# A change to a kernel

A Trainium2 kernel in raw Bass. Each change is traced through the code before it is run; then its result is given, and at the end why.

## The inputs

From the reference program:

~~~python
kernel_name = 'mk_dlrm_tower_d1_rec_r8_f5af3c'
~~~

The reference program's inputs, by name, type and shape:

~~~text
dense_ctx: float32 [2048, 16]
ids: int32 [2048, 27]
tbl_0: float32 [1000, 128]
tbl_1: float32 [1250, 128]
tbl_2: float32 [1000, 128]
tbl_3: float32 [1000, 128]
tbl_4: float32 [1250, 128]
tbl_5: float32 [1250, 128]
tbl_6: float32 [125000, 128]
tbl_7: float32 [12500, 128]
tbl_8: float32 [1250, 128]
tbl_9: float32 [12500, 128]
tbl_10: float32 [1250, 128]
tbl_11: float32 [1250, 128]
tbl_12: float32 [1250, 128]
tbl_13: float32 [1250, 128]
tbl_14: float32 [1250, 128]
tbl_15: float32 [12500, 128]
tbl_16: float32 [1000, 128]
tbl_17: float32 [12500, 128]
tbl_18: float32 [1000, 128]
tbl_19: float32 [12500, 128]
tbl_20: float32 [1000, 128]
tbl_21: float32 [1250, 128]
tbl_22: float32 [12500, 128]
tbl_23: float32 [1000, 128]
tbl_24: float32 [1000, 128]
tbl_25: float32 [1000, 128]
tbl_26: float32 [1000, 128]
W_top1: float32 [367, 512]
b_top1: float32 [512]
W_top2: float32 [512, 256]
b_top2: float32 [256]
W_top3: float32 [256, 1]
~~~

## The kernel

This version passes the check below.

~~~python
from contextlib import ExitStack
import numpy as np
import concourse.bass as bass
from concourse import mybir
F32 = mybir.dt.float32
BF16 = mybir.dt.bfloat16
F16 = mybir.dt.float16
I32 = mybir.dt.int32
ALU = mybir.AluOpType
ACT = mybir.ActivationFunctionType
P = 128
B, NF, D, CTX = 2048, 27, 128, 16
H1, H2 = 512, 256
TILES = 2
PAIRS = B // (TILES * P)
W = TILES * P
SIZES = [1000, 1250, 1000, 1000, 1250, 1250, 125000, 12500, 1250, 12500, 1250, 1250, 1250, 1250,
         1250, 12500, 1000, 12500, 1000, 12500, 1000, 1250, 12500, 1000, 1000, 1000, 1000]
MM_ROWS, CH = 1000, 8
MP = MM_ROWS // CH
NM = 8
MM_TABLES = [f for f in range(NF) if SIZES[f] == MM_ROWS][:NM]
GATHERED = [f for f in range(NF) if f not in MM_TABLES]
NG = len(GATHERED)
SLOTS = GATHERED + MM_TABLES
PARTS = 3
LOOK = NM // 2
TR = [range(a, min(a + 4, NG)) for a in range(0, NG, 4)]
NT = len(TR)
EMB_JOBS = LOOK + TILES * NT
Q, G = 4, 32
GS = 8
STEPS = G // GS
SHIFTS, RUN = NF // 2, 9
PAIRS_CH = SHIFTS * RUN
KCH = NF // RUN
CTX_CH = [P - PAIRS_CH, CTX - (P - PAIRS_CH), 0]
K1 = [PAIRS_CH + n for n in CTX_CH]
JEXT = NF + SHIFTS
SLOT = 32
MLP_JOBS = 6
BANKS = 2
N1, N2 = H1 // P, H2 // P
def first_layer_rows():
    rows = np.zeros((P, KCH), np.int32)
    for c in range(KCH):
        for s in range(1, SHIFTS + 1):
            for r in range(RUN):
                i = c * RUN + r
                a, b = sorted((SLOTS[i], SLOTS[(i + s) % NF]))
                rows[(s - 1) * RUN + r, c] = b * (b - 1) // 2 + a
        for k in range(CTX_CH[c]):
            rows[PAIRS_CH + k, c] = NF * (NF - 1) // 2 + sum(CTX_CH[:c]) + k
    return rows
def dlrm_tower(nc, ids, ids_mm, w1_rows, ident_in, dense_ctx, tables, W1, b1, W2, b2, W3, out):
    with ExitStack() as ctx:
        def sb(name, shape, dt):
            return ctx.enter_context(nc.sbuf_tensor(name, shape, dt))
        def ps(name, shape):
            return ctx.enter_context(nc.psum_tensor(name, shape, F32))
        def sem(name):
            return ctx.enter_context(nc.semaphore(name))
        ident = sb("ident", [P, P], F32)
        row_of = sb("row_of", [P, CH], F32)
        row_of_i = sb("row_of_i", [P, CH], I32)
        w1_idx = sb("w1_idx", [P, KCH], I32)
        w1_sb = sb("w1_sb", [P, KCH, H1], F32)
        w2_sb = sb("w2_sb", [P, N1, H2], F32)
        w3_sb = sb("w3_sb", [P, N2], F32)
        b1_sb = sb("b1_sb", [P, N1], F32)
        b2_sb = sb("b2_sb", [P, N2], F32)
        parts = sb("parts", [P, NM, PARTS, CH * D], BF16)
        stage = sb("stage", [P, 2, CH * D], F32)
        rest = sb("rest", [P, 2, CH * D], F32)
        idx = sb("idx", [P, TILES, NF], I32)
        rows = sb("rows", [P, TILES, NG, D], F32)
        ids_b = sb("ids_b", [P, NM, W], I32)
        ids_h = sb("ids_h", [P, NM, W], F16)
        onehot = sb("onehot", [P, NM, CH, W], BF16)
        embT = sb("embT", [P, TILES, P, SLOT], F32)
        blocks = sb("blocks", [P, TILES, NF, G], F32)
        turned = sb("turned", [P, TILES, JEXT * 32], F32)
        z = sb("z", [P, TILES, KCH, P], F32)
        zT = sb("zT", [P, KCH, W], F32)
        h1 = sb("h1", [P, N1, W], F32)
        h2 = sb("h2", [P, N2, W], F32)
        y = sb("y", [1, B], F32)
        emb_ps = [ps(f"emb_ps{k}", [P, 512]) for k in range(2)]
        gram_ps = [ps(f"gram_ps{k}", [P, 2, 512]) for k in range(2)]
        mlp_ps = [ps(f"mlp_ps{k}", [P, 512]) for k in range(2)]
        s_const = sem("s_const")
        s_w1idx = sem("s_w1idx")
        s_w1 = sem("s_w1")
        s_stage = [sem(f"s_stage{k}") for k in range(2)]
        s_part0 = sem("s_part0")
        s_rest = sem("s_rest")
        s_part1 = sem("s_part1")
        s_part2 = sem("s_part2")
        s_rowi = sem("s_rowi")
        s_row = sem("s_row")
        s_pad = sem("s_pad")
        s_idx = [sem(f"s_idx{t}") for t in range(TILES)]
        s_idsb = sem("s_idsb")
        s_ctx = sem("s_ctx")
        s_rows = [[sem(f"s_rows{t}_{k}") for k in range(NT)] for t in range(TILES)]
        pool_waited = sem("pool_waited")
        s_ids = sem("s_ids")
        s_onehot = sem("s_onehot")
        emb_filled = sem("emb_filled")
        emb_moved = sem("emb_moved")
        gram_filled = sem("gram_filled")
        gram_dve = sem("gram_dve")
        gram_act = sem("gram_act")
        s_turned = sem("s_turned")
        s_ext = sem("s_ext")
        s_z = sem("s_z")
        mlp_filled = sem("mlp_filled")
        mlp_moved = sem("mlp_moved")
        s_out = sem("s_out")
        def past(eng, s, value):
            if not (isinstance(value, int) and value <= 0):
                eng.wait_ge(s, value)
        def sweep(eng, body):
            body(0, True, False)
            with eng.Fori(1, PAIRS - 1) as p:
                body(p, False, False)
            body(PAIRS - 1, False, True)
        def sb_view(tile, first, dims, start=0, count=P):
            full = tile[:]
            pitch = full.ap[0][0]
            return bass.AP(full.tensor, start * pitch + first, [[pitch, count], *dims])
        block = ctx.enter_context(nc.Block())
        @block.sync
        def _(sp):
            def load_ids(p):
                src = ids_mm[:, bass.ts(p, W)]
                sp.dma_start(ids_b[:], src.partition_broadcast(P)).then_inc(s_idsb, 16)
            def load_idx(p, t):
                sp.dma_start(idx[:, t, :], ids[bass.ts(p * TILES + t, P), :]).then_inc(s_idx[t], 16)
            def load_table(k):
                src = tables[MM_TABLES[k]].rearrange("(p c) d -> p (c d)", c=CH)
                sp.dma_start(stage[0:MP, k % 2, :], src).then_inc(s_stage[k % 2], 16)
            def store_y(p):
                sp.dma_start(out[bass.ts(p, W), :].rearrange("n o -> o n"), y[:, bass.ts(p, W)]).then_inc(s_out, 16)
            load_idx(0, 0)
            load_idx(0, 1)
            load_ids(0)
            load_table(0)
            load_table(1)
            sp.dma_start(ident[:], ident_in).then_inc(s_const, 16)
            sp.dma_start(w1_idx[:], w1_rows).then_inc(s_w1idx, 16)
            sp.dma_start(w2_sb[:], W2.rearrange("(k p) n -> p k n", p=P)).then_inc(s_const, 16)
            with nc.allow_non_contiguous_dma(reason="short vectors, once"):
                sp.dma_start(w3_sb[:], W3.rearrange("(k p) n -> p (k n)", p=P)).then_inc(s_const, 16)
                sp.dma_start(b1_sb[:], b1.rearrange("(k p) -> p k", p=P)).then_inc(s_const, 16)
                sp.dma_start(b2_sb[:], b2.rearrange("(k p) -> p k", p=P)).then_inc(s_const, 16)
            for k in range(2, NM):
                sp.wait_ge(s_rest, k - 1)
                sp.wait_ge(s_part0, k - 1)
                load_table(k)
            def body(p, first, last):
                if first:
                    sp.wait_ge(s_pad, 2)
                past(sp, mlp_filled, (p - 1) * MLP_JOBS + TILES)
                src = dense_ctx[bass.ts(p, W), :].rearrange("(t p) c -> p t c", p=P)
                for c in range(KCH):
                    if CTX_CH[c]:
                        at = sum(CTX_CH[:c])
                        sp.dma_start(z[:, :, c, PAIRS_CH:PAIRS_CH + CTX_CH[c]], src[:, :, at:at + CTX_CH[c]]
                                     ).then_inc(s_ctx, 16)
                if not last:
                    sp.wait_ge(s_ids, p + 1)
                    load_ids(p + 1)
                    for t in range(TILES):
                        sp.wait_ge(emb_filled, p * EMB_JOBS + LOOK + (t + 1) * NT)
                        load_idx(p + 1, t)
                if not first:
                    sp.wait_ge(mlp_moved, BANKS + p * MLP_JOBS)
                    store_y(p - 1)
            sweep(sp, body)
            sp.wait_ge(mlp_moved, BANKS + PAIRS * MLP_JOBS)
            store_y(PAIRS - 1)
            sp.wait_ge(s_out, PAIRS * 16)
        @block.gpsimd
        def _(pool):
            pool.iota(row_of_i[:], [[1, CH]], base=0, channel_multiplier=CH).then_inc(s_rowi, 1)
            def load_w1():
                pool.wait_ge(s_w1idx, 16)
                for c in range(KCH):
                    n = K1[c]
                    pool.indirect_dma_start(w1_sb[0:n, c, :], None, W1,
                                            bass.IndirectOffsetOnAxis(w1_idx[0:n, c:c + 1], 0)
                                            ).then_inc(s_w1, 16)
            def body(p, first, last):
                for t in range(TILES):
                    pool.wait_ge(s_idx[t], (p + 1) * 16)
                    for k in range(NT):
                        past(pool, emb_filled, (p - 1) * EMB_JOBS + LOOK + t * NT + k + 1)
                        pool.sem_inc(pool_waited, 1)
                        for n in TR[k]:
                            f = GATHERED[n]
                            pool.indirect_dma_start(rows[:, t, n, :], None, tables[f],
                                                    bass.IndirectOffsetOnAxis(idx[:, t, f:f + 1], 0)
                                                    ).then_inc(s_rows[t][k], 16)
                if first:
                    load_w1()
            sweep(pool, body)
        @block.scalar
        def _(act):
            def split_first(k):
                act.wait_ge(s_stage[k % 2], 16 * (k // 2 + 1))
                nc.scalar.activation(parts[0:MP, k, 0, :], stage[0:MP, k % 2, :], ACT.Copy).then_inc(s_part0, 1)
            def split_second(k):
                act.wait_ge(s_rest, k + 1)
                nc.scalar.activation(parts[0:MP, k, 1, :], rest[0:MP, k % 2, :], ACT.Copy).then_inc(s_part1, 1)
            def move_lookup(p, k):
                job = p * EMB_JOBS + k
                act.wait_ge(emb_filled, job + 1)
                dst = sb_view(embT, NG + 2 * k, [[1, 2], [SLOT, W]])
                src = emb_ps[k % 2][:].rearrange("d (f b) -> d f b", f=2)
                nc.scalar.activation(dst, src, ACT.Copy).then_inc(emb_moved, 1)
            def move_rows(p, t, k):
                n = len(TR[k])
                job = LOOK + t * NT + k
                act.wait_ge(emb_filled, p * EMB_JOBS + job + 1)
                dst = sb_view(embT, t * P * SLOT + TR[k][0], [[1, n], [SLOT, P]])
                src = emb_ps[job % 2][:, 0:n * P].rearrange("d (f b) -> d f b", f=n)
                nc.scalar.activation(dst, src, ACT.Copy).then_inc(emb_moved, 1)
            def move_z(p, t):
                act.wait_ge(mlp_filled, p * MLP_JOBS + t + 1)
                nc.scalar.activation(zT[:, :, t * P:(t + 1) * P],
                                     mlp_ps[t][:, 0:KCH * P].rearrange("k (c b) -> k c b", c=KCH),
                                     ACT.Copy).then_inc(mlp_moved, 1)
            def bias_relu(dst, bias, p, job, ns):
                act.wait_ge(mlp_filled, p * MLP_JOBS + job + 1)
                for m, n in enumerate(ns):
                    last = nc.scalar.activation(dst[:, n, :], mlp_ps[job % 2][:, m * W:(m + 1) * W], ACT.Relu,
                                                bias=bias[:, n:n + 1])
                last.then_inc(mlp_moved, 1)
            def move_y(p):
                act.wait_ge(mlp_filled, (p + 1) * MLP_JOBS)
                nc.scalar.activation(y[:, bass.ts(p, W)], mlp_ps[1][0:1, 0:W], ACT.Copy).then_inc(mlp_moved, 1)
            def keep_blocks(p, t, s):
                step = t * STEPS + s
                act.wait_ge(gram_filled, p * TILES * STEPS + step + 1)
                past(act, s_turned, (p - 1) * TILES + t + 1)
                for q in range(Q):
                    src = gram_ps[1][q * 32:(q + 1) * 32, :, 0:4 * Q * NF].rearrange(
                        "i h (g c) -> i h g c", g=4)[:, :, :, q * NF:(q + 1) * NF]
                    dst = sb_view(blocks, t * NF * G + GS * s, [[4, 2], [1, 4], [G, NF]], q * 32, 32)
                    last = nc.scalar.activation(dst, src, ACT.Copy)
                last.then_inc(gram_act, 1)
            def layers(p, step):
                if step == 0:
                    move_z(p, 0)
                    move_z(p, 1)
                elif step == 1:
                    act.wait_ge(s_const, 16 * 5)
                    bias_relu(h1, b1_sb, p, 2, (0, 1))
                    bias_relu(h1, b1_sb, p, 3, (2, 3))
                elif step == 2:
                    bias_relu(h2, b2_sb, p, 4, (0, 1))
                else:
                    move_y(p)
            act.sem_inc(mlp_moved, BANKS)
            split_first(0)
            for k in range(NM):
                if k + 1 < NM:
                    split_first(k + 1)
                split_second(k)
                if k >= 5 and k % 2:
                    move_lookup(0, (k - 5) // 2)
            def body(p, first, last):
                for k in range(LOOK):
                    if not first:
                        layers(p - 1, k)
                    if not (first and k <= (NM - 6) // 2):
                        move_lookup(p, k)
                for t in range(TILES):
                    for k in range(NT):
                        move_rows(p, t, k)
                    for s in range(1, STEPS, 2):
                        keep_blocks(p, t, s)
            sweep(act, body)
            for k in range(LOOK):
                layers(PAIRS - 1, k)
        @block.vector
        def _(dve):
            def split_rest(k):
                dve.wait_ge(s_stage[k % 2], 16 * (k // 2 + 1))
                dve.wait_ge(s_part0, k + 1)
                if k >= 2:
                    dve.wait_ge(s_part2, k - 1)
                    dve.wait_ge(s_part1, k - 1)
                nc.vector.tensor_tensor(rest[0:MP, k % 2, :], stage[0:MP, k % 2, :], parts[0:MP, k, 0, :],
                                        ALU.subtract).then_inc(s_rest, 1)
            def split_third(k):
                dve.wait_ge(s_part1, k + 1)
                dve.wait_ge(s_rest, k + 1)
                nc.vector.tensor_tensor(parts[0:MP, k, 2, :], rest[0:MP, k % 2, :], parts[0:MP, k, 1, :],
                                        ALU.subtract).then_inc(s_part2, 1)
            def convert_ids(p):
                dve.wait_ge(s_idsb, (p + 1) * 16)
                nc.vector.tensor_copy(ids_h[:], ids_b[:]).then_inc(s_ids, 1)
                dve.wait_ge(s_ids, p + 1)
            def make_onehot(p, k):
                past(dve, emb_filled, (p - 1) * EMB_JOBS + k // 2 + 1)
                for c in range(CH):
                    last = nc.vector.tensor_scalar(onehot[:, k, c, :], ids_h[:, k, :], row_of[:, c:c + 1], None,
                                                   ALU.is_equal)
                last.then_inc(s_onehot, 1)
            def keep_blocks(p, t, s):
                step = t * STEPS + s
                dve.wait_ge(gram_filled, p * TILES * STEPS + step + 1)
                for q in range(Q):
                    src = gram_ps[0][q * 32:(q + 1) * 32, :, 0:4 * Q * NF].rearrange(
                        "i h (g c) -> i h g c", g=4)[:, :, :, q * NF:(q + 1) * NF]
                    dst = sb_view(blocks, t * NF * G + GS * s, [[4, 2], [1, 4], [G, NF]], q * 32, 32)
                    last = nc.vector.tensor_copy(dst, src)
                last.then_inc(gram_dve, 1)
            def turn(p, t):
                dve.wait_ge(gram_dve, (p * TILES + t + 1) * (STEPS // 2))
                dve.wait_ge(gram_act, (p * TILES + t + 1) * (STEPS // 2))
                past(dve, s_z, (p - 1) * TILES + t + 1)
                nc.vector.transpose(turned[:, t, 0:NF * G], blocks[:, t, :, :].rearrange("p j g -> p (j g)")
                                    ).then_inc(s_turned, 1)
                dve.wait_ge(s_turned, p * TILES + t + 1)
                nc.vector.tensor_copy(turned[:, t, NF * 32:], turned[:, t, 0:SHIFTS * 32]).then_inc(s_ext, 1)
                dve.wait_ge(s_ext, p * TILES + t + 1)
                past(dve, mlp_filled, (p - 1) * MLP_JOBS + t + 1)
                src = sb_view(turned, t * JEXT * 32 + 32, [[33 * RUN, KCH], [32, SHIFTS], [33, RUN]])
                dst = z[:, t, :, 0:PAIRS_CH].rearrange("b c (s r) -> b c s r", r=RUN)
                nc.vector.tensor_copy(dst, src).then_inc(s_z, 1)
            dve.memset(embT[:, :, :, NF:], 0.0).then_inc(s_pad, 1)
            dve.memset(z[:, :, 1:, PAIRS_CH:], 0.0).then_inc(s_pad, 1)
            dve.wait_ge(s_rowi, 1)
            nc.vector.tensor_copy(row_of[:], row_of_i[:]).then_inc(s_row, 1)
            convert_ids(0)
            dve.wait_ge(s_row, 1)
            split_rest(0)
            for k in range(NM):
                if k + 1 < NM:
                    split_rest(k + 1)
                split_third(k)
                make_onehot(0, k)
            def body(p, first, last):
                for t in range(TILES):
                    for s in range(0, STEPS, 2):
                        keep_blocks(p, t, s)
                    turn(p, t)
                    if t == 0 and not last:
                        convert_ids(p + 1)
                        for k in range(NM):
                            make_onehot(p + 1, k)
            sweep(dve, body)
        @block.tensor
        def _(pe):
            def lookup(p, k):
                past(pe, emb_moved, p * EMB_JOBS + k - 1)
                for m in range(2):
                    f = 2 * k + m
                    pe.wait_ge(s_onehot, p * NM + f + 1)
                    if isinstance(p, int) and p == 0:
                        pe.wait_ge(s_part2, f + 1)
                        pe.wait_ge(s_part1, f + 1)
                    for c in range(CH):
                        for part in range(PARTS):
                            last = nc.tensor.matmul(emb_ps[k % 2][:, m * W:(m + 1) * W],
                                                    parts[0:MP, f, part, c * D:(c + 1) * D],
                                                    onehot[0:MP, f, c, :],
                                                    start=(c == 0 and part == 0),
                                                    stop=(c == CH - 1 and part == PARTS - 1))
                last.then_inc(emb_filled, 1)
            def transpose_rows(p, t, k):
                job = LOOK + t * NT + k
                past(pe, emb_moved, p * EMB_JOBS + job - 1)
                pe.wait_ge(s_rows[t][k], (p + 1) * 16 * len(TR[k]))
                for m, n in enumerate(TR[k]):
                    last = nc.tensor.transpose(emb_ps[job % 2][:, m * P:(m + 1) * P], rows[:, t, n, :], ident[:])
                last.then_inc(emb_filled, 1)
            def gram(p, t, s):
                step = t * STEPS + s
                past(pe, (gram_dve, gram_act)[s % 2], p * (TILES * STEPS // 2) + step // 2)
                for g in range(GS):
                    four = embT[:, t, (GS * s + g) * Q:(GS * s + g + 1) * Q, :]
                    last = nc.tensor.matmul(gram_ps[s % 2][:, g // 4, (g % 4) * Q * NF:(g % 4 + 1) * Q * NF],
                                            four.rearrange("d q f -> d (q f)"), four[:, :, 0:NF],
                                            start=True, stop=True)
                last.then_inc(gram_filled, 1)
            def transpose_z(p, t):
                pe.wait_ge(s_z, p * TILES + t + 1)
                pe.wait_ge(s_ctx, (p + 1) * 16 * sum(n > 0 for n in CTX_CH))
                pe.wait_ge(mlp_moved, p * MLP_JOBS + t + 1)
                for c in range(KCH):
                    last = nc.tensor.transpose(mlp_ps[t][:, c * P:(c + 1) * P], z[:, t, c, :], ident[:])
                last.then_inc(mlp_filled, 1)
            def layers(p, step):
                base = p * MLP_JOBS
                if step == 0:
                    transpose_z(p, 0)
                    transpose_z(p, 1)
                elif step == 1:
                    pe.wait_ge(s_w1, 16 * KCH)
                    pe.wait_ge(s_const, 16 * 5)
                    for job in (2, 3):
                        pe.wait_ge(mlp_moved, BANKS + base + 2)
                        for m in range(2):
                            n = 2 * (job - 2) + m
                            for c in range(KCH):
                                last = nc.tensor.matmul(mlp_ps[job % 2][:, m * W:(m + 1) * W],
                                                        w1_sb[0:K1[c], c, n * P:(n + 1) * P], zT[0:K1[c], c, :],
                                                        start=(c == 0), stop=(c == KCH - 1))
                        last.then_inc(mlp_filled, 1)
                elif step == 2:
                    pe.wait_ge(mlp_moved, BANKS + base + 4)
                    for m in range(N2):
                        for n in range(N1):
                            last = nc.tensor.matmul(mlp_ps[0][:, m * W:(m + 1) * W],
                                                    w2_sb[:, n, m * P:(m + 1) * P], h1[:, n, :],
                                                    start=(n == 0), stop=(n == N1 - 1))
                    last.then_inc(mlp_filled, 1)
                else:
                    pe.wait_ge(mlp_moved, BANKS + base + 5)
                    for m in range(N2):
                        last = nc.tensor.matmul(mlp_ps[1][0:1, 0:W], w3_sb[:, m:m + 1], h2[:, m, :],
                                                start=(m == 0), stop=(m == N2 - 1))
                    last.then_inc(mlp_filled, 1)
            pe.wait_ge(s_const, 16 * 5)
            pe.wait_ge(s_pad, 1)
            def body(p, first, last):
                for k in range(LOOK):
                    if not first:
                        layers(p - 1, k)
                    lookup(p, k)
                for t in range(TILES):
                    for k in range(NT):
                        transpose_rows(p, t, k)
                    pe.wait_ge(emb_moved, p * EMB_JOBS + LOOK + (t + 1) * NT)
                    for s in range(STEPS):
                        gram(p, t, s)
            sweep(pe, body)
            for k in range(LOOK):
                layers(PAIRS - 1, k)
def kernel(**inputs):
    import concourse.bacc as bacc
    from concourse.bass_utils import run_bass_kernel_spmd
    nc = bacc.Bacc("TRN2", target_bir_lowering=False, num_devices=1)
    arrays = {}
    def give(name, a):
        a = np.ascontiguousarray(a)
        arrays[name] = a
        return nc.dram_tensor(name, a.shape, mybir.dt.from_np(a.dtype), kind="ExternalInput").ap()
    ids_in = np.asarray(inputs["ids"]).reshape(B // P, Q, G, NF).transpose(0, 2, 1, 3).reshape(B, NF)
    ids = give("in_ids", ids_in)
    ids_mm = give("in_ids_mm", ids_in[:, MM_TABLES].T)
    w1_rows = give("in_w1_rows", first_layer_rows())
    ident = give("in_ident", np.eye(P, dtype=np.float32))
    dense_ctx = give("in_dense_ctx", inputs["dense_ctx"])
    tables = [give(f"in_tbl_{f}", inputs[f"tbl_{f}"]) for f in range(NF)]
    W1, b1, W2, b2, W3 = (give(f"in_{n}", inputs[n]) for n in ("W_top1", "b_top1", "W_top2", "b_top2", "W_top3"))
    out = nc.dram_tensor("out", (B, 1), F32, kind="ExternalOutput").ap()
    dlrm_tower(nc, ids, ids_mm, w1_rows, ident, dense_ctx, tables, W1, b1, W2, b2, W3, out)
    r = run_bass_kernel_spmd(nc, [arrays], core_ids=[0])
    return r.results[0]["out"]
~~~

## The check

Each version is built for the chip and then run in the instruction-level simulator with its race detector on. The run must end, and the outputs must be finite and agree with the reference within bounds. A version can fail by a data race, a semaphore race, a deadlock, NaN or inf, wrong values, a read of memory that it has not written, or a refusal by the build. The simulator fills memory that was never written with NaN and refuses most reads of bytes that still belong to an earlier tile. The race detector takes semaphore waits and drains, with what follows from them, as order. Queue order serves between TensorE's matmuls and transposes, except in the row-tile case below; on another engine it does not order a compute instruction's write after an earlier compute instruction's read, whatever the distance. It also counts as data races, when nothing orders them, two engines on one PSUM bank and 32-partition quadrant, reads included; two matmuls from different row tiles of one tiling mode into one bank and quadrant; and two Pool instructions in which different Q7 cores both read or both write the same 16 partitions, the cores being counted from each operand's start partition. A wait on an engine's compute instruction covers its earlier compute instructions. Most reads of SBUF or PSUM bytes last written under another tensor's name are refused, padding included.

## Change 1, to the kernel above

~~~diff
--- before.py
+++ after.py
@@ -18,13 +18,15 @@
          1250, 12500, 1000, 12500, 1000, 12500, 1000, 1250, 12500, 1000, 1000, 1000, 1000]
 MM_ROWS, CH = 1000, 8
 MP = MM_ROWS // CH
-NM = 8
+NM = 7
 MM_TABLES = [f for f in range(NF) if SIZES[f] == MM_ROWS][:NM]
 GATHERED = [f for f in range(NF) if f not in MM_TABLES]
 NG = len(GATHERED)
 SLOTS = GATHERED + MM_TABLES
 PARTS = 3
-LOOK = NM // 2
+LOOK = 4
+LK = [range(NM * k // LOOK, NM * (k + 1) // LOOK) for k in range(LOOK)]
+JOB_OF = {f: k for k in range(LOOK) for f in LK[k]}
 TR = [range(a, min(a + 4, NG)) for a in range(0, NG, 4)]
 NT = len(TR)
 EMB_JOBS = LOOK + TILES * NT
@@ -159,6 +161,9 @@
                 sp.wait_ge(s_part0, k - 1)
                 load_table(k)
             def body(p, first, last):
+                if not last:
+                    sp.wait_ge(s_ids, p + 1)
+                    load_ids(p + 1)
                 if first:
                     sp.wait_ge(s_pad, 2)
                 past(sp, mlp_filled, (p - 1) * MLP_JOBS + TILES)
@@ -169,8 +174,6 @@
                         sp.dma_start(z[:, :, c, PAIRS_CH:PAIRS_CH + CTX_CH[c]], src[:, :, at:at + CTX_CH[c]]
                                      ).then_inc(s_ctx, 16)
                 if not last:
-                    sp.wait_ge(s_ids, p + 1)
-                    load_ids(p + 1)
                     for t in range(TILES):
                         sp.wait_ge(emb_filled, p * EMB_JOBS + LOOK + (t + 1) * NT)
                         load_idx(p + 1, t)
@@ -216,8 +219,9 @@
             def move_lookup(p, k):
                 job = p * EMB_JOBS + k
                 act.wait_ge(emb_filled, job + 1)
-                dst = sb_view(embT, NG + 2 * k, [[1, 2], [SLOT, W]])
-                src = emb_ps[k % 2][:].rearrange("d (f b) -> d f b", f=2)
+                n = len(LK[k])
+                dst = sb_view(embT, NG + LK[k][0], [[1, n], [SLOT, W]])
+                src = emb_ps[k % 2][:, 0:n * W].rearrange("d (f b) -> d f b", f=n)
                 nc.scalar.activation(dst, src, ACT.Copy).then_inc(emb_moved, 1)
             def move_rows(p, t, k):
                 n = len(TR[k])
@@ -264,17 +268,19 @@
                     move_y(p)
             act.sem_inc(mlp_moved, BANKS)
             split_first(0)
+            moved = 0
             for k in range(NM):
                 if k + 1 < NM:
                     split_first(k + 1)
                 split_second(k)
-                if k >= 5 and k % 2:
-                    move_lookup(0, (k - 5) // 2)
+                if k > LK[moved][-1] + 3:
+                    move_lookup(0, moved)
+                    moved += 1
             def body(p, first, last):
                 for k in range(LOOK):
                     if not first:
                         layers(p - 1, k)
-                    if not (first and k <= (NM - 6) // 2):
+                    if not (first and k < moved):
                         move_lookup(p, k)
                 for t in range(TILES):
                     for k in range(NT):
@@ -301,10 +307,11 @@
                                         ALU.subtract).then_inc(s_part2, 1)
             def convert_ids(p):
                 dve.wait_ge(s_idsb, (p + 1) * 16)
+                past(dve, s_onehot, p * NM)
                 nc.vector.tensor_copy(ids_h[:], ids_b[:]).then_inc(s_ids, 1)
                 dve.wait_ge(s_ids, p + 1)
             def make_onehot(p, k):
-                past(dve, emb_filled, (p - 1) * EMB_JOBS + k // 2 + 1)
+                past(dve, emb_filled, (p - 1) * EMB_JOBS + JOB_OF[k] + 1)
                 for c in range(CH):
                     last = nc.vector.tensor_scalar(onehot[:, k, c, :], ids_h[:, k, :], row_of[:, c:c + 1], None,
                                                    ALU.is_equal)
@@ -344,21 +351,20 @@
                 split_third(k)
                 make_onehot(0, k)
             def body(p, first, last):
+                if not last:
+                    convert_ids(p + 1)
+                    for k in range(NM):
+                        make_onehot(p + 1, k)
                 for t in range(TILES):
                     for s in range(0, STEPS, 2):
                         keep_blocks(p, t, s)
                     turn(p, t)
-                    if t == 0 and not last:
-                        convert_ids(p + 1)
-                        for k in range(NM):
-                            make_onehot(p + 1, k)
             sweep(dve, body)
         @block.tensor
         def _(pe):
             def lookup(p, k):
                 past(pe, emb_moved, p * EMB_JOBS + k - 1)
-                for m in range(2):
-                    f = 2 * k + m
+                for m, f in enumerate(LK[k]):
                     pe.wait_ge(s_onehot, p * NM + f + 1)
                     if isinstance(p, int) and p == 0:
                         pe.wait_ge(s_part2, f + 1)
~~~

### Trace

1. Hunks in order.
- Constants: NM 8→7, LOOK fixed at 4, new LK and JOB_OF. These reshape parts, ids_b, ids_h, onehot, rows, TR and the table split.
- Sync body: the `s_ids` wait and `load_ids(p + 1)` move to the top, ahead of the ctx loads.
- Scalar: move_lookup takes its width from LK[k]; the prologue uses a `moved` counter.
- Vector: convert_ids gains a wait on s_onehot; make_onehot waits by JOB_OF; convert and one-hot work moves to the top of the body.
- Tensor: lookup walks LK[k].

2. Constants by hand. Tables of 1000 rows are 0, 2, 3, 16, 18, 20, 23, 24, 25, 26. The first seven end at 23, so table 24 becomes gathered and NG = 20. TR is five groups of 4, NT = 5, EMB_JOBS = 4 + 10 = 14. LK = [0], [1,2], [3,4], [5,6]; JOB_OF = 0,1,1,2,2,3,3. SLOTS still holds 27 entries, and first_layer_rows follows it. ids_mm takes 7 columns to match ids_b [P, 7, W]. parts, onehot and the ids buffers shrink by far more than rows grows (2·128·4 bytes), so space is no issue.

3. Do the wider row jobs fit? Group 4 now has four tables: `emb_ps[job % 2][:, m * P:(m + 1) * P]` reaches column 512, exactly one 2 KiB bank. s_rows reaches 64 per pair, and the wait is `16 * len(TR[k])` = 64 per pair. It fits.

4. Lookup widths. For k=0, n=1: matmuls write columns 0:256 only. ACT reads `emb_ps[k % 2][:, 0:n * W]`, so the unwritten half stays unread. For k=1..3 the read is 512 columns, both halves written. Destinations are 20; 21,22; 23,24; 25,26, the SLOTS positions of those tables. Pads from 27 belong to the memset. All 27 columns get written before gram.

Accumulation: the second group's start in the same bank clears bits only after the first group has ended, so nothing still accumulating loses its bits; the Trainium skill's PSUM page says bits are cleared, not data.

5. Bank reuse: lookup k waits emb_moved ≥ 14p+k−1, the move of job k−2 on the same bank. Since LOOK and EMB_JOBS are even, parity holds: job 4 uses bank 0 and waits for 3 moves; the next pair's job 0 waits 14p−1 for job 12 of the last pair, also bank 0. Closed by `past(pe, emb_moved, p * EMB_JOBS + k - 1)`.

6. ACT prologue. Condition `k > LK[moved][-1] + 3`: k=4 > 3 moves job 0; k=5 > 5 is false; k=6 > 5 moves job 1; moved = 2. Body 0 skips k < 2 and moves 2 and 3. No job is skipped or doubled.

Could it block? At k=4 ACT has issued split_first(5) and split_second(4). Job 0 needs s_part2 ≥ 1, s_part1 ≥ 1 and s_onehot ≥ 1, all in DVE's trip 0, which needs s_part0 ≥ 2. At k=6 job 1 needs f=2: DVE trip 2, which calls split_rest(3) with s_part0 ≥ 4 and s_part1 ≥ 2. ACT has passed those. PE needs s_const 80, loaded before tables 2..6. Stage reloads need at most s_rest 5 and s_part0 5. No cycle.

7. ids_h overwrite. Now convert_ids(1) follows the prologue's make_onehot(0, ·) directly, and Vector queue order does not order a write after a read. Is that open? `past(dve, s_onehot, p * NM)` with p=1 demands 7, the count after the seventh one-hot, and covers earlier instructions. For a middle pair 5, convert_ids(5) demands 35, made by five sets of 7. The reads of ids_h after conversion wait on s_ids p+1. Closed both ways.

8. onehot overwrite. make_onehot(p+1, k) waits emb_filled ≥ 14p + JOB_OF[k] + 1. For p=0, k=2: 2, meaning job 1, which reads tables 1 and 2. k=3: 3, job 2. k=6: 4, job 3. The old k//2 would have given 2 for k=3, too early, but JOB_OF replaced it. In the prologue the value is ≤ 0 and is skipped. lookup waits `p * NM + f + 1`, in the same order as the increments.

9. ids_b. load_ids(p+1) waits s_ids ≥ p+1, so convert_ids(p) has read ids_b. That conversion waited s_idsb (p+1)·16, so the next 16 increments start after the previous wait has been met. One load is in flight at a time; no semaphore race.

10. Deadlock from the hoist. DVE body q opens by waiting for load_ids(q+1), issued at the top of sync body q. Sync must leave body q−1: it needs emb_filled 14q and, for q ≥ 2, mlp_moved 2+6(q−1), the layers of pair q−2. DVE at body q has finished keep_blocks(q−1, 1, ·), so 14q is already reached; layers(q−2) run in PE and ACT bodies q−1, without DVE body q. Sync's own s_ids ≥ q+1 comes from DVE body q−1.

Had load_ids stayed below the ctx wait, mlp_filled 6(q−1)+2 would still come from PE body q; the present order needs even less.

11. Then DVE needs lookups (q, 0..3) finished before keep_blocks(q). PE interleaves them with layers(q−1, k): step 0 needs s_z 2q, from turn(q−1, 1), done; s_ctx 32q from sync body q−1, which waited mlp_filled 6(q−2)+2, reached in PE body q−1. Later steps need only ACT moves and constants. lookup(q) needs s_onehot 7q+f+1, made at DVE body q−1's top. ACT body q has the same interleaving, and its earlier keep_blocks needed s_turned 2(q−1) at most. No cycle. At q=0 there are no layers, and sync reaches body 0 after table 6. At q=7 DVE skips conversion and sync skips loading.

12. Waits lost between turn(p,0) and keep_blocks(p,1). Blocks of t=1 were last read by turn(p−1,1), closed by `dve.wait_ge(s_turned, p * TILES + t + 1)`. turned[1] is closed by the s_z wait, z[1] by mlp_filled. None leaned on the moved block.

13. embT: move_lookup(p+1) overwrites bytes gram(p) reads. ACT waits emb_filled of that lookup, which PE issues after gram, and a wait covers earlier instructions. idx reload still waits emb_filled 14p+4+5(t+1), after the gathers have landed.

14. Operand checks: the [1,1] step in move_lookup's AP is an ordinary size-one dimension; the f16 ids stay below 1000 and are exact. Weighing: no race, cycle or wrong index was found. The riskiest new access is the early write of ids_h at the top of the body, closed by `past(dve, s_onehot, p * NM)`. The forecast is that the version passes.

Verdict before the run: it passes the check (chance of passing: 93 in 100).

### Result

The version passed the check.

## Why change 1 passed

A near version read memory that it had not written, or went out of bounds:

~~~text
RuntimeError: Attempt to read data for sbuf tensor embT (id: 23) accessed memory that's partially uninitialized
~~~

From that version to this one:

~~~diff
--- before.py
+++ after.py
@@ -25,5 +25,7 @@
 SLOTS = GATHERED + MM_TABLES
 PARTS = 3
-LOOK = NM // 2
+LOOK = 4
+LK = [range(NM * k // LOOK, NM * (k + 1) // LOOK) for k in range(LOOK)]
+JOB_OF = {f: k for k in range(LOOK) for f in LK[k]}
 TR = [range(a, min(a + 4, NG)) for a in range(0, NG, 4)]
 NT = len(TR)
@@ -218,6 +220,7 @@
                 job = p * EMB_JOBS + k
                 act.wait_ge(emb_filled, job + 1)
-                dst = sb_view(embT, NG + 2 * k, [[1, 2], [SLOT, W]])
-                src = emb_ps[k % 2][:].rearrange("d (f b) -> d f b", f=2)
+                n = len(LK[k])
+                dst = sb_view(embT, NG + LK[k][0], [[1, n], [SLOT, W]])
+                src = emb_ps[k % 2][:, 0:n * W].rearrange("d (f b) -> d f b", f=n)
                 nc.scalar.activation(dst, src, ACT.Copy).then_inc(emb_moved, 1)
             def move_rows(p, t, k):
@@ -266,15 +269,17 @@
             act.sem_inc(mlp_moved, BANKS)
             split_first(0)
+            moved = 0
             for k in range(NM):
                 if k + 1 < NM:
                     split_first(k + 1)
                 split_second(k)
-                if k >= 5 and k % 2:
-                    move_lookup(0, (k - 5) // 2)
+                if k > LK[moved][-1] + 3:
+                    move_lookup(0, moved)
+                    moved += 1
             def body(p, first, last):
                 for k in range(LOOK):
                     if not first:
                         layers(p - 1, k)
-                    if not (first and k <= (NM - 6) // 2):
+                    if not (first and k < moved):
                         move_lookup(p, k)
                 for t in range(TILES):
@@ -307,5 +312,5 @@
                 dve.wait_ge(s_ids, p + 1)
             def make_onehot(p, k):
-                past(dve, emb_filled, (p - 1) * EMB_JOBS + k // 2 + 1)
+                past(dve, emb_filled, (p - 1) * EMB_JOBS + JOB_OF[k] + 1)
                 for c in range(CH):
                     last = nc.vector.tensor_scalar(onehot[:, k, c, :], ids_h[:, k, :], row_of[:, c:c + 1], None,
@@ -360,6 +365,5 @@
             def lookup(p, k):
                 past(pe, emb_moved, p * EMB_JOBS + k - 1)
-                for m in range(2):
-                    f = 2 * k + m
+                for m, f in enumerate(LK[k]):
                     pe.wait_ge(s_onehot, p * NM + f + 1)
                     if isinstance(p, int) and p == 0:
~~~

The easiest place to break was the odd table count. With `NM = 7`, the first kernel's `LOOK = NM // 2`, which the near version keeps, gives 3 jobs, and `[[1, 2], [SLOT, W]]` moves two tables per job, which fills columns 20 to 25 of embT. The memset `embT[:, :, :, NF:]` begins at 27, and the row moves fill 0 to 19, so column 26 has no writer. `gram` reads all 32 columns of each slot.

That fits the near version's message, a partly uninitialized read of `embT`. The diff between the two versions leaves the `NM` line alone, so the near version also has `NM = 7`. The message names the tensor, not the reader; `gram` is the only reader of `embT` in the code.

The cure is `LK`, with `LOOK = 4`: ranges 0, 1-2, 3-4, 5-6. `lookup` walks the same range, and `move_lookup` reads only `0:n * W` and writes `NG + LK[k][0]` onward, so columns 20 to 26 each get one writer. The rule that a read of unwritten bytes is refused comes from the check and the message. In the older kernel `NM = 8` made 4 pairs and protected the same lines.

The hoisted conversion is held by `past(dve, s_onehot, p * NM)`.

The trace in hindsight. Step 4 decided it: destinations "20; 21,22; 23,24; 25,26", with the row moves to 0 to 19 and the memset from 27, cover every column that `gram` reads. The near version's message bears out that this cover mattered. Steps 7 and 8 close the other real risks, the early overwrite of `ids_h` and of `onehot`; steps 10 and 11 close the deadlock question. Recounted: `EMB_JOBS` 14, `moved` 2, `JOB_OF` 0,1,1,2,2,3,3, `s_ctx` 32 per pair.

One slip changes nothing: step 6 puts `s_part1` in DVE's trip 0, but ACT's `split_second(0)` raises it, which ACT has issued by then. The result settles the races and the deadlock in the simulator only; the chip was not run.

To carry over. When a count that was split into equal pairs becomes odd, check that the job ranges still cover every item, and that each column the consumer reads has a writer.
